# A change to a kernel

A Trainium2 kernel in Tile for eight cores. Each change is traced through the code before it is run; then its result is given, and at the end why.

## The inputs

From the reference program:

~~~python
kernel_name = 'mk_seq_preln_d2_jaxref_r8_a04901'
~~~

The reference program's inputs, by name, type and shape, before any split over the cores:

~~~text
L0_attn_x: bfloat16 [4, 512, 256]
L0_attn_W_q: bfloat16 [256, 256]
L0_attn_W_k: bfloat16 [256, 256]
L0_attn_W_v: bfloat16 [256, 256]
L0_attn_W_o: bfloat16 [256, 256]
L0_ffn_Wr: bfloat16 [256, 12]
L0_ffn_br: bfloat16 [12]
L0_ffn_w1: bfloat16 [12, 256, 640]
L0_ffn_b1: bfloat16 [12, 640]
L0_ffn_w2: bfloat16 [12, 640, 256]
L0_ffn_b2: bfloat16 [12, 256]
L0_ffn_Wp1: bfloat16 [256, 128]
L0_ffn_bp1: bfloat16 [128]
L0_ffn_Wp2: bfloat16 [128, 1]
L0_ffn_bp2: bfloat16 [1]
L1_attn_kv_k: bfloat16 [32, 128, 256]
L1_attn_kv_v: bfloat16 [32, 128, 256]
L1_attn_Wq: bfloat16 [256, 256]
L1_attn_Wo: bfloat16 [256, 256]
L1_ffn_gate_w: bfloat16 [8, 256]
L1_ffn_w_gate: bfloat16 [8, 256, 176]
L1_ffn_w_up: bfloat16 [8, 256, 176]
L1_ffn_w_down: bfloat16 [8, 176, 256]
L1_ffn_shgate_w: bfloat16 [256]
L1_ffn_shw_gate: bfloat16 [256, 352]
L1_ffn_shw_up: bfloat16 [256, 352]
L1_ffn_shw_down: bfloat16 [352, 256]
~~~

## The kernel

This version passes the check below. Parts that the changes do not touch are left out, as marked.

~~~python
import numpy as np
import concourse.bass as bass
import concourse.tile as tile
from concourse import mybir
from concourse.masks import make_identity
from contextlib import ExitStack
BF = mybir.dt.bfloat16
HF = mybir.dt.float16
F32 = mybir.dt.float32
I32 = mybir.dt.int32
ACT = mybir.ActivationFunctionType
OP = mybir.AluOpType
AX = mybir.AxisListType
GROUP = [list(range(8))]
NH = 1760
NT = 14
Z_MIN, Z_MAX = 1e-25, 1e32
def input_shard_spec():
    return {"L0_attn_x": ("core_a", None, None)}
def kernel(tc, ins, outs):
    nc = tc.nc
    PE, V, A, G = nc.tensor, nc.vector, nc.scalar, nc.gpsimd
    ins = {k: v[tuple(slice(None) for _ in v.shape)] for k, v in ins.items()}
    x = ins["L0_attn_x"]
    out = outs[0][:, :, :]
    with ExitStack() as es:
        pf = es.enter_context(tc.psum_pool(name="pf", bufs=1))
        F = lambda s, d, n: pf.tile(s, d, name=n, tag="f", bufs=1)
# ... lines 29 to 33 left out
        sp = es2.enter_context(tc.sbuf_pool(name="a0", bufs=1))
        kvp = es2.enter_context(tc.sbuf_pool(name="kvp", bufs=1))
        A.preload_act_table_set("natural_log_exp_and_others")
        quarter = nc.sync.snap(nc.sync.partition_id() % 4)
        xb = early.tile([128, 4, 2, 256], BF, name="xb")
        xo = x.rearrange("g (c p) d -> c p g d", p=128)
        for j in range(4):
            idx = quarter if j == 0 else nc.sync.snap((quarter + j) % 4)
            nc.sync.dma_start(out=xb[:, j, :, :], in_=xo[bass.ds(idx, 1)].rearrange("o p g d -> p (o g) d"))
        def load(name, shape, src, eng=nc.sync, dtype=BF, pool=None):
            t = (pool or wp).tile(shape, dtype, name=name)
            eng.dma_start(out=t[:], in_=src)
            return t
# ... lines 47 to 54 left out
        SYNC = mybir.DependencyInfo(mybir.DependencyClass.Sync, mybir.DependencyReason.DATA)
        def big(out_, in_):
            d = nc.sync.dma_start(out=out_, in_=in_)
            if len(bulk) >= 3:
                tc.add_manual_dep(d.ins, bulk[-3].ins.name, SYNC)
            if held:
                tc.add_manual_dep(d.ins, held.pop().ins.name, SYNC)
            bulk.append(d)
        held = []
        def hold(inst):
            held[:] = [inst]
        def load_kv(dst, src, c):
            t = kvp.tile([128, 4, 256], BF, name="kv", tag="kv", bufs=8)
            big(t[:], src[:, c * 4:(c + 1) * 4, :])
            dst[c] = t
        def load_w(e):
            w1[e] = wp.tile([128, 2, 640], BF, name=f"w1_{e}")
            big(w1[e][:], kt2(ins["L0_ffn_w1"][e]))
            w2[e] = wp.tile([128, 5, 256], BF, name=f"w2_{e}")
            big(w2[e][:], ins["L0_ffn_w2"][e].rearrange("(t p) h -> p t h", p=128))
# ... lines 75 to 92 left out
        idf = const.tile([128, 128], F32, name="idf")
        make_identity(nc, idf[:])
        idb = const.tile([128, 128], BF, name="idb")
        G.tensor_copy(idb[:], idf[:])
        idh = const.tile([128, 128], HF, name="idh")
        idi = G.tensor_copy(idh[:], idf[:])
        onesf = const.tile([128, 128], F32, name="onesf")
        V.memset(onesf[:], 1.0)
        epst = const.tile([128, 1], F32, name="epst")
        V.memset(epst[:], 1e-5)
        parm = const.tile([128, 2], F32, name="parm")
        V.reduce_sum(parm[:], idf[:].rearrange("p (a b d) -> p b a d", b=2, d=16), axis=AX.XY)
        sel9f = const.tile([9, NT * 128], BF, name="sel9f")
        vp = wp.tile([128, 32, 16, 32], BF, name="vp")
        with tc.issue_after(idi.ins):
            G.memset(sel9f[:], 1.0)
            G.affine_select(out=sel9f[:, 0:1408].rearrange("k (e i) -> k e i", e=8), in_=sel9f[:, 0:1408].rearrange("k (e i) -> k e i", e=8),
                            compare_op=OP.is_equal, fill=0.0, base=0, pattern=[[-1, 8], [0, 176]], channel_multiplier=1)
            G.affine_select(out=sel9f[:, 1408:1792], in_=sel9f[:, 1408:1792],
                            compare_op=OP.is_equal, fill=0.0, base=-8, pattern=[[0, 384]], channel_multiplier=1)
            for c in range(4):
                G.memset(vp[:, c * 8:(c + 1) * 8, :, 16:32], 1.0)
        def rstd(var, n, pool, nm):
            ln = pool.tile([128, n, 1], F32, name=f"ln{nm}")
            A.activation(ln[:], var, ACT.Ln, bias=epst[:])
            rs = pool.tile([128, n, 1], F32, name=f"rs{nm}")
            ex = A.activation(rs[:], ln[:], ACT.Exp, scale=-0.5)
            return rs, ex
        def ln_stats(xs, pool, nm):
            n = len(xs)
            mv = pool.tile([128, n, 2], F32, name=f"mv{nm}")
            for i, xx in enumerate(xs):
                st = pool.tile([128, 6], F32, name=f"st{nm}{i}")
                V.bn_stats(st[:], xx)
                V.bn_aggr(mv[:, i, :], st[:])
            return mv
        def ln_apply(xs, outs_, mv, pool, nm, act_from=99):
            n = len(xs)
            rs, ex = rstd(mv[:, :, 1:2], n, pool, nm)
            if act_from < n:
                nb = pool.tile([128, n, 1], F32, name=f"nb{nm}")
                V.scalar_tensor_tensor(nb[:], mv[:, :, 0:1], -1.0, rs[:], OP.mult, OP.mult)
            for i, xx in enumerate(xs):
                if i < act_from:
                    V.tensor_scalar(outs_[i], xx, mv[:, i, 0:1], rs[:, i, :], OP.subtract, OP.mult)
                else:
                    A.activation(outs_[i], xx, ACT.Identity, bias=nb[:, i, :], scale=rs[:, i, :])
            return ex
        kT1 = act.tile([128, 2, 4096], BF, name="kT1")
        mine8 = act.tile([8, 128], F32, name="mine8")
        wp2b = act.tile([128, 128], F32, name="wp2b")
        thr = act.tile([128, 1], F32, name="thr")
        vbase = nc.vector.snap((nc.vector.partition_id() // 4) * 4)
        x1 = act.tile([128, 2, 256], F32, name="x1")
        x2 = act.tile([128, 2, 256], F32, name="x2")
        acc = act.tile([128, 2, 256], F32, name="acc")
        xTb = act.tile([128, 2, 2, 128], HF, name="xTb")
        mwf = act.tile([128, 2, 12], F32, name="mwf")
        mwT = act.tile([12, 2, 128], HF, name="mwT")
        qe = act.tile([128, 2, 2, 2, 128], HF, name="qe")
        b1T = act.tile([128, 60], F32, name="b1T")
        wqT = act.tile([128, 2, 256], BF, name="wqT")
        woT = act.tile([128, 2, 256], BF, name="woT")
        g9 = act.tile([128, 2, 9], F32, name="g9")
        wp1f = act.tile([128, 2, 128], F32, name="wp1f")
        on = act.tile([128, 2, 256], HF, name="on")
        x4 = act.tile([128, 2, 256], BF, name="x4")
        def moe_up(g, ph):
            hrs = [act.tile([128, 5, 128], HF, name="hr", tag="hr", bufs=12) for _ in range(12)]
# ... lines 162 to 189 left out
        def moe(g, ph, py):
            def relu(hr, t, src, e):
                bb = b1T[:, e * 5 + t:e * 5 + t + 1]
                V.tensor_scalar(hr[:, t, :], src, bb, 0.0, OP.add, OP.max)
            def up(dst, e, t):
                for k in range(2):
                    PE.matmul(dst, w1[e][:, k, t * 128:(t + 1) * 128], xTb[:, g, k, :], start=(k == 0), stop=(k == 1))
            def scale_add(src, e):
                if e == 0:
                    V.tensor_scalar(acc[:, g, :], src, mwf[:, g, e:e + 1], None, OP.mult)
                else:
                    V.scalar_tensor_tensor(acc[:, g, :], src, mwf[:, g, e:e + 1], acc[:, g, :], OP.mult, OP.add)
            prev = None
            for e in range(13):
                if e < 12:
                    hr = act.tile([128, 5, 128], HF, name="hr", tag="hr", bufs=12)
                    hp = ph([128, 4, 128], F32, "hp")
                    for t in range(4):
                        up(hp[:, t, :], e, t)
# ... lines 209 to 213 left out
                if e < 12:
                    up(yp[:, 256:384], e, 4)
                if prev is not None:
                    for t in range(5):
                        PE.matmul(yp[:, 0:256], prev[:, t, :], w2[e - 1][:, t, :], start=(t == 0), stop=(t == 4))
                if e == 12:
                    PE.matmul(yp[:, 256:512], mwT[:, g, :], b2[:], start=True, stop=True)
                yield
                if e < 12:
                    relu(hr, 4, yp[:, 256:384], e)
                if prev is not None:
                    scale_add(yp[:, 0:256], e - 1)
                if e == 12:
# ... lines 227 to 230 left out
        def gate_q(g, pt_, sp, idle):
            pT = pt_([128, 2], F32, "pT")
            for k in range(2):
                PE.matmul(pT[:, k:k + 1], acc[:, g, k * 128:(k + 1) * 128], onesf[:, 0:1], start=True, stop=True)
            yield
            pTs = sp.tile([128, 2], F32, name=f"pTs{g}")
            V.tensor_scalar(pTs[:], pT[:], 1.0 / 512.0, None, OP.mult)
            yield
            z1 = pt_([1, 128], F32, "z1")
            for k in range(2):
                PE.matmul(z1[:], pTs[:, k:k + 1], wp1f[:, k, :], start=(k == 0), stop=(k == 1))
            yield
            zm = sp.tile([1, 128], F32, name=f"zm{g}")
            V.scalar_tensor_tensor(zm[:], bp1[:], 0.25, z1[:], OP.mult, OP.add)
            yield
            zall = sp.tile([8, 128], F32, name=f"zall{g}")
            with tc.collective(replica_groups=GROUP, shared_outs=[zall[:]], sems=1) as cc:
                (recv,) = cc.sems
                cc.remote_dma_broadcast_einops(zall[:], zm[:], remote_sem=recv, repeat="R p f -> S (R p) f")
                cc.wait_inc(recv, 16, acquire=[zall[:]])
            xs = sp.tile([128, 256], F32, name=f"xs{g}")
            V.tensor_add(xs[:], acc[:, g, :], x1[:, g, :])
            for _ in range(idle):
                yield
            zb = pt_([128, 128], F32, "zb")
            gate_mm.append(PE.matmul(zb[:], mine8[:], zall[:], start=True, stop=True))
            yield
            zs = sp.tile([128, 128], F32, name=f"zs{g}")
            gp = sp.tile([128, 1], F32, name=f"gp{g}")
            V.scalar_tensor_tensor(zs[:], zb[:], 0.0, wp2b[:], OP.max, OP.mult, accum_out=gp[:])
            V.tensor_scalar(gp[:], gp[:], thr[:], -0.8, OP.is_gt, OP.mult)
            V.scalar_tensor_tensor(x2[:, g, :], acc[:, g, :], gp[:], xs[:], OP.mult, OP.add)
            mv = ln_stats([x2[:, g, :]], sp, f"c{g}")
            yield
            yield
            xn2 = sp.tile([128, 256], HF, name=f"xn2{g}")
            ln_apply([x2[:, g, :]], [xn2[:]], mv, sp, f"c{g}")
            yield
            tp = pt_([128, 2, 128], HF, "tpx")
            for k in range(2):
                PE.transpose(tp[:, k, :], xn2[:, k * 128:(k + 1) * 128], idh[:])
            yield
            xT2 = sp.tile([128, 2, 128], HF, name=f"xT2{g}")
            V.tensor_copy(xT2[:], tp[:])
            yield
            qp = pt_([128, 2, 128], F32, "qp")
            for hf in range(2):
                for k in range(2):
                    PE.matmul(qp[:, hf, :], wqT[:, k, hf * 128:(hf + 1) * 128], xT2[:, k, :], start=(k == 0), stop=(k == 1))
            yield
            V.tensor_scalar(qe[:, g, :, 0, :], qp[:], parm[:, 0:1], None, OP.mult)
            if g == 0:
                A.activation(qe[:, g, :, 1, :], qp[:], ACT.Copy, scale=parm[:, 1:2])
            else:
                V.tensor_scalar(qe[:, g, :, 1, :], qp[:], parm[:, 1:2], None, OP.mult)
            yield
        def ffn(g, ph, sp, tail):
            tp = ph([128, 2, 128], HF, "tpo")
            for k in range(2):
                PE.transpose(tp[:, k, :], on[:, g, k * 128:(k + 1) * 128], idh[:])
            yield
            onT = sp.tile([128, 2, 128], HF, name="onT")
            V.tensor_copy(onT[:], tp[:])
            yield
            xp = ph([128, 256], F32, "xp")
            for k in range(2):
                PE.matmul(xp[:], onT[:, k, :], woT[:, k, :], start=(k == 0), stop=(k == 1))
            yield
            x3 = sp.tile([128, 256], F32, name="x3")
            V.tensor_add(x3[:], xp[:], x2[:, g, :])
            mv = ln_stats([x3[:]], sp, "d")
            yield
            yield
            xn3 = sp.tile([128, 256], F32, name="xn3")
            ex = ln_apply([x3[:]], [xn3[:]], mv, sp, "d")
            yield
            tp = ph([128, 2, 128], F32, "tpf")
            for k in range(2):
                PE.transpose(tp[:, k, :], xn3[:, k * 128:(k + 1) * 128], idf[:])
            yield
            xTb3 = sp.tile([128, 2, 128], HF, name="xTb3")
            xTf = sp.tile([128, 2, 128], F32, name="xTf")
            V.tensor_copy(xTf[:], tp[:])
            V.tensor_copy(xTb3[:], tp[:])
            yield
            lp = ph([128, 9], F32, "lp")
            for k in range(2):
                PE.matmul(lp[:], xTf[:, k, :], g9[:, k, :], start=(k == 0), stop=(k == 1))
            yield
            lg = sp.tile([128, 9], F32, name="lg")
            V.tensor_copy(lg[:], lp[:])
            m8 = sp.tile([128, 8], F32, name="m8")
            V.max(m8[:], lg[:, 0:8])
            nm = sp.tile([128, 1], F32, name="nm")
            V.tensor_scalar(nm[:], m8[:, 0:1], -1.0, None, OP.mult)
            cf = sp.tile([128, 8], F32, name="cf")
            V.tensor_scalar(cf[:], lg[:, 0:8], m8[:, 1:2], None, OP.is_ge)
            yield
            yield
            ex = sp.tile([128, 8], F32, name="ex")
            exi = A.activation(ex[:], lg[:, 0:8], ACT.Exp, bias=nm[:])
            if tail:
                with tc.issue_after(exi.ins):
                    A.preload_act_table_set("silu_and_others")
            sg = sp.tile([128, 1], F32, name="sg")
            A.activation(sg[:], lg[:, 8:9], ACT.Tanh, scale=0.5)
            s2 = sp.tile([128, 1], F32, name="s2")
            V.scalar_tensor_tensor(cf[:], ex[:], 1.0, cf[:], OP.mult, OP.mult, accum_out=s2[:])
            V.reciprocal(s2[:], s2[:])
            cmb = sp.tile([128, 9], HF, name="cmb")
            w = 1.0 if tail else 0.5
            V.tensor_scalar(cmb[:, 0:8], cf[:], s2[:], w, OP.mult, OP.mult)
            V.tensor_scalar(cmb[:, 8:9], sg[:], 0.5 * w, 0.5 * w, OP.mult, OP.add)
            yield
            ctp = ph([9, 128], HF, "ctp")
            PE.transpose(ctp[:], cmb[:], idh[:])
            yield
            cT = sp.tile([9, 128], HF, name="cT")
            V.tensor_copy(cT[:], ctp[:])
            yield
            cbs = sp.tile([128, NT, 128], HF, name="cbs")
            for c in range(4):
                n = min(4, NT - c * 4)
                cb = ph([128, n, 128], F32, "cb")
                for i in range(n):
                    PE.matmul(cb[:, i, :], sel9f[:, (c * 4 + i) * 128:(c * 4 + i + 1) * 128], cT[:], start=True, stop=True)
                yield
                V.tensor_copy(cbs[:, c * 4:c * 4 + n, :], cb[:])
                yield
            h3 = sp.tile([128, NT, 128], HF, name="h3")
            step = 2 if tail else 1
            for t0 in range(0, NT, step):
                gu = ph([128, 2, step, 128], F32, "gu")
                rs = [128 if t0 + i < 13 else 96 for i in range(step)]
                for i in range(step):
                    t = t0 + i
                    cs = slice(t * 128, t * 128 + rs[i])
                    for k in range(2):
                        PE.matmul(gu[0:rs[i], 0, i, :], wg[:, k, cs], xTb3[:, k, :], start=(k == 0), stop=(k == 1))
                    for k in range(2):
                        PE.matmul(gu[0:rs[i], 1, i, :], wu[:, k, cs], xTb3[:, k, :], start=(k == 0), stop=(k == 1))
                yield
                parts = [(0, step, rs[0])] if len(set(rs)) == 1 else [(0, 1, 128), (1, 2, 96)]
                for a, b, r in parts:
                    sl = slice(t0 + a, t0 + b)
                    th_ = sp.tile([128, 2, 128], HF, name="th", tag="th", bufs=3)
                    if tail:
                        A.activation(th_[0:r, a:b, :], gu[0:r, 0, a:b, :], ACT.Silu)
                        V.tensor_mul(h3[0:r, sl, :], th_[0:r, a:b, :], gu[0:r, 1, a:b, :])
                    else:
                        A.activation(th_[0:r, a:b, :], gu[0:r, 0, a:b, :], ACT.Tanh, scale=0.5)
                        h1 = sp.tile([128, 2, 128], HF, name="h1", tag="h1", bufs=2)
                        V.scalar_tensor_tensor(h1[0:r, a:b, :], th_[0:r, a:b, :], 1.0, gu[0:r, 0, a:b, :], OP.add, OP.mult)
                        V.tensor_mul(h3[0:r, sl, :], h1[0:r, a:b, :], gu[0:r, 1, a:b, :])
                    V.tensor_mul(h3[0:r, sl, :], h3[0:r, sl, :], cbs[0:r, sl, :])
                yield
            yo = ph([128, 256], F32, "yo")
            for t in range(NT):
                r = 128 if t < 13 else 96
                PE.matmul(yo[:], h3[0:r, t, :], wd[0:r, t, :], start=(t == 0), stop=(t == NT - 1))
                if t in (4, 9):
                    yield
                    yield
            yield
            V.tensor_add(x4[:, g, :], yo[:], x3[:])
            yield
        def send(g):
            ev = sp.tile([128, 8, 256], BF, name="ev")
            with tc.collective(replica_groups=GROUP, shared_outs=[ev[:]], sems=1) as cc:
                (recv,) = cc.sems
                cc.remote_dma_broadcast_einops(ev[:], x4[:, g, :], remote_sem=recv, repeat="R p f -> S p R f")
                cc.wait_inc(recv, 16, acquire=[ev[:]])
            ov = out.rearrange("(a b) (c p) d -> b p a c d", b=2, p=128)
            for a in range(2):
                nc.sync.dma_start(out=ov[g, :, a], in_=ev[:, a * 4:(a + 1) * 4, :])
        with tc.psum_pool(name="pre", bufs=1) as ps:
            T = lambda shape, dt, name: ps.tile(shape, dt, name=name, tag="t", bufs=2)
            M = lambda shape, dt, name: ps.tile(shape, dt, name=name, tag="m", bufs=3)
            K = lambda shape, dt, name: ps.tile(shape, dt, name=name, tag="k", bufs=2)
            xn = sp.tile([128, 2, 4, 256], HF, name="xn")
            for g in range(2):
                xs_ = [xb[:, j, g, :] for j in range(4)]
                mv = ln_stats(xs_, sp, f"a{g}")
                ln_apply(xs_, [xn[:, g, j, :] for j in range(4)], mv, sp, f"a{g}", act_from=2)
            wT = {}
            for nm, w in (("q", wq), ("k", wk), ("v", wv)):
# ... lines 417 to 420 left out
                wT[nm] = sp.tile([128, 2, 256], BF, name=f"w{nm}T")
                A.copy(wT[nm][:], tp[:])
            wa = sp.tile([128, 2, 256], HF, name="wa")
            wvo = sp.tile([128, 2, 256], HF, name="wvo")
            for dst, l, r in ((wa, wT["q"], wT["k"]), (wvo, wT["v"], wo)):
                mp = M([128, 2, 256], F32, "mpw")
                for d in range(2):
                    for e in range(2):
                        PE.matmul(mp[:, d, :], l[:, e, d * 128:(d + 1) * 128], r[:, e, :], start=(e == 0), stop=(e == 1))
                A.copy(dst[:], mp[:])
            wrf = sp.tile([128, 2, 12], F32, name="wrf")
            brf = sp.tile([1, 12], F32, name="brf")
            brb = sp.tile([128, 12], F32, name="brb")
            st = sp.tile([128, 2, 24], F32, name="stt")
            def ktrans(c):
                for k in range(2):
                    ktp = K([128, 512], BF, "ktp")
                    for j in range(4):
                        PE.transpose(ktp[:, j * 128:(j + 1) * 128], kraw[c][:, j, k * 128:(k + 1) * 128], idb[:])
                    if k == 0 or c < 4:
                        A.copy(kT1[:, k, c * 512:(c + 1) * 512], ktp[:])
                    else:
                        V.tensor_copy(kT1[:, k, c * 512:(c + 1) * 512], ktp[:])
            def l0(g):
                xnT = sp.tile([128, 2, 512], HF, name=f"xnT{g}")
                tp = T([128, 2, 4, 128], HF, "tpx")
                for k in range(2):
                    for j in range(4):
                        PE.transpose(tp[:, k, j, :], xn[:, g, j, k * 128:(k + 1) * 128], idh[:])
                V.tensor_copy(xnT[:, 0, :], tp[:, 0, :, :].rearrange("p j t -> p (j t)"))
                A.copy(xnT[:, 1, :], tp[:, 1, :, :].rearrange("p j t -> p (j t)"))
                yield
                qp = M([128, 2, 128], F32, "qp0")
# ... lines 454 to 456 left out
                q2 = sp.tile([128, 2, 128], HF, name=f"q2{g}")
# ... lines 458 to 462 left out
                nmx = sp.tile([128, 1], F32, name=f"nmx{g}")
                V.reduce_max(nmx[:], s[:], axis=AX.X)
                V.tensor_scalar(nmx[:], nmx[:], -1.0 / 16.0, None, OP.mult)
                p0 = sp.tile([128, 4, 128], HF, name=f"p0{g}")
                zz = sp.tile([128, 1], F32, name=f"zz{g}")
                A.activation(p0[:].rearrange("p j t -> p (j t)"), s[:], ACT.Exp, bias=nmx[:], scale=1.0 / 16.0, accum_out=zz[:])
                rz = sp.tile([128, 1], F32, name=f"rz{g}")
                V.reciprocal(rz[:], zz[:])
                yield
                tp = T([128, 4, 128], HF, "tpp")
                for j in range(4):
                    PE.transpose(tp[:, j, :], p0[:, j, :], idh[:])
                pT0 = sp.tile([128, 4, 128], HF, name=f"pT0{g}")
                V.tensor_copy(pT0[:], tp[:])
# ... lines 477 to 481 left out
                oxs = sp.tile([128, 2, 128], HF, name=f"oxs{g}")
# ... lines 483 to 489 left out
                xn1 = sp.tile([128, 256], F32, name=f"xn1{g}")
# ... lines 491 to 495 left out
                xTf = sp.tile([128, 2, 128], F32, name=f"xTf0{g}")
# ... lines 497 to 502 left out
                lg = sp.tile([128, 12], F32, name=f"lg0{g}")
                V.tensor_add(lg[:], lp[:], brb[:])
                m8 = sp.tile([128, 8], F32, name=f"m80{g}")
                V.max(m8[:], lg[:])
                nm = sp.tile([128, 1], F32, name=f"nm0{g}")
                V.tensor_scalar(nm[:], m8[:, 0:1], -1.0, None, OP.mult)
                ex = sp.tile([128, 12], F32, name=f"ex0{g}")
                z = sp.tile([128, 1], F32, name=f"z0{g}")
                A.activation(ex[:], lg[:], ACT.Exp, bias=nm[:], accum_out=z[:])
                V.tensor_scalar(st[:, g, 12:24], lg[:], m8[:, 2:3], None, OP.is_ge)
                rz2 = sp.tile([128, 1], F32, name=f"rz2{g}")
                V.reciprocal(rz2[:], z[:])
                V.tensor_scalar(ex[:], ex[:], -1.0, None, OP.add)
                sl = sp.tile([128, 12], F32, name=f"sl0{g}")
                A.activation(sl[:], ex[:], ACT.Exp, scale=rz2[:])
                s3 = sp.tile([128, 1], F32, name=f"s3{g}")
# ... lines 519 to 550 left out
            mine = sp.tile([1, 24], F32, name="mine")
            every = sp.tile([8, 24], F32, name="every")
# ... lines 553 to 567 left out
            web = sp.tile([128, 12], F32, name="web")
            V.tensor_scalar(web[:], wps[:, 12:24], 1.0, None, OP.max)
            V.reciprocal(web[:], web[:])
            V.tensor_mul(web[:], web[:], wps[:, 0:12])
            for g in range(2):
                V.tensor_mul(mwf[:, g, :], st[:, g, 12:24], web[:])
            def vcopy(c):
                G.tensor_copy(vp[:, c * 4:(c + 1) * 4, :, 0:16], vraw[c][:].rearrange("p t (h d) -> p t h d", d=16))
            def prep():
                V.tensor_copy(wp1f[:], wp1[:])
                row = sp.tile([1, 264], F32, name="row")
                V.memset(row[:, 0:8], 0.0)
                V.memset(row[:, bass.ds(vbase, 4)], 1.0)
                V.tensor_copy(row[:, 8:136], wp2[:])
                V.tensor_scalar(row[:, 136:137], bp2[:], -1.0, float(np.log(7.0 / 3.0)), OP.mult, OP.add)
                tp = T([128, 129], F32, "tpg")
                PE.matmul(tp[:], onesf[0:1, :], row[:, 8:137], start=True, stop=True)
                V.tensor_copy(wp2b[:], tp[:, 0:128])
                V.tensor_copy(thr[:], tp[:, 128:129])
                tp = T([8, 128], F32, "tpm")
                PE.matmul(tp[:], row[:, 0:8], onesf[0:1, :], start=True, stop=True)
                V.tensor_copy(mine8[:], tp[:])
                yield
                for c in range(4):
                    vcopy(c)
                for dst, w in ((wqT, wq1), (woT, wo1)):
                    tp = T([128, 2, 256], BF, "tpw1")
                    for jt in range(2):
# ... lines 596 to 600 left out
                for k in range(2):
                    PE.transpose(tp[:, k, 0:8], gw[:, k * 128:(k + 1) * 128], idb[0:8, 0:8])
                    PE.transpose(tp[:, k, 8:9], shg[:, k * 128:(k + 1) * 128], idb[0:1, 0:1])
                V.tensor_copy(g9[:], tp[:, :, 0:9])
                yield
            mtp = T([12, 2, 128], F32, "mtp")
            for g in range(2):
                PE.transpose(mtp[:, g, :], mwf[:, g, :], idf[:])
            V.tensor_copy(mwT[:], mtp[:])
            moe_down(0, hrs, K)
            for _ in prep():
                pass
            moe_b = moe(1, F, F)
            done = object()
# ... lines 615 to 626 left out
        sp = es.enter_context(tc.sbuf_pool(name="a3", bufs=1, reuse_waits="tile"))
        fw = es.enter_context(tc.sbuf_pool(name="fw", bufs=1, reuse_waits="tile"))
        wg = fw.tile([128, 2, NH], BF, name="wg")
        wu = fw.tile([128, 2, NH], BF, name="wu")
        for e in range(8):
            big(wg[:, :, e * 176:(e + 1) * 176], kt2(ins["L1_ffn_w_gate"][e]))
            big(wu[:, :, e * 176:(e + 1) * 176], kt2(ins["L1_ffn_w_up"][e]))
        big(wg[:, :, 1408:], kt2(ins["L1_ffn_shw_gate"]))
        big(wu[:, :, 1408:], kt2(ins["L1_ffn_shw_up"]))
        wd = fw.tile([128, NT, 256], BF, name="wd")
        big(wd[:, 0:11, :], ins["L1_ffn_w_down"].rearrange("e h d -> (e h) d").rearrange("(t p) d -> p t d", p=128))
        big(wd[:, 11:13, :], ins["L1_ffn_shw_down"][0:256].rearrange("(t p) d -> p t d", p=128))
        big(wd[0:96, 13, :], ins["L1_ffn_shw_down"][256:352])
        with tc.psum_pool(name="pS", bufs=1, reuse_waits="tile") as ps, \
                tc.manual_schedule(engines={mybir.EngineType.PE, mybir.EngineType.Activation, mybir.EngineType.DVE}):
            og = {}
            def scores(g, hg, kq):
                hf, par = hg // 2, hg % 2
                s = [ps.tile([128, 2, 512], F32, name="s", tag="s", bufs=3) for _ in range(2)]
                for kk in range(4):
                    kt = kq * 4 + kk
                    for j in range(4):
                        PE.matmul(s[j // 2][:, j % 2, kk * 128:(kk + 1) * 128], kT1[j * 32:(j + 1) * 32, hf, kt * 128:(kt + 1) * 128],
                                  qe[j * 32:(j + 1) * 32, g, hf, par, :], start=True, stop=True, tile_position=(j * 32, 0))
                return s
            def expo(s):
                p = sp.tile([128, 2, 512], BF, name="p", tag="p", bufs=6)
                A.activation(p[:], s[:], ACT.Exp, scale=0.25)
                return p
            def pv(g, hg, kq, p):
                hf, par = hg // 2, hg % 2
                if kq == 0:
                    og[g, hg] = ps.tile([128, 128], F32, name="og", tag="og", bufs=1)
                o = og[g, hg]
                for kk in range(4):
                    kt = kq * 4 + kk
                    for j in range(4):
                        PE.matmul(o[j * 32:(j + 1) * 32, :], vp[:, kt, hf * 8 + 2 * j + par, :], p[j // 2][:, j % 2, kk * 128:(kk + 1) * 128],
                                  start=(kt == 0), stop=(kt == 31), tile_position=(0, j * 32))
            osbs = {}
            okc = sp.tile([128, 2, 2], F32, name="okc")
            V.memset(okc[:], 0.0)
            def check(g, zr, hgs):
                t = sp.tile([128, 16], F32, name="okt", tag="okt", bufs=2)
                n = 4 * len(hgs)
                V.tensor_scalar(t[:, 0:n], zr, 1.0 / Z_MAX, None, OP.is_ge)
                V.scalar_tensor_tensor(t[:, 0:n], zr, 1.0 / Z_MIN, t[:, 0:n], OP.is_le, OP.mult, accum_out=okc[:, g, hgs[-1] // 3:hgs[-1] // 3 + 1] if g else okc[:, 0, 0:1])
            def exact(g):
                for hf in range(2):
                    for par in range(2):
                        for j in range(4):
                            h = hf * 8 + 2 * j + par
                            rows = slice(j * 32, (j + 1) * 32)
                            def sc(c):
                                s = F([128, 512], F32, "xs")
                                PE.matmul(s[:], qe[rows, g, hf, par, :], kT1[rows, hf, c * 512:(c + 1) * 512],
                                          start=True, stop=True, tile_position=(j * 32, 0))
                                return s
                            mx = sp.tile([128, 8], F32, name="xmx", tag="xmx", bufs=1)
                            for c in range(8):
                                V.reduce_max(mx[:, c:c + 1], sc(c)[:], axis=AX.X)
                            nb = sp.tile([128, 1], F32, name="xnb", tag="xnb", bufs=1)
                            V.reduce_max(nb[:], mx[:], axis=AX.X)
                            V.tensor_scalar(nb[:], nb[:], -0.25, None, OP.mult)
                            os_ = sp.tile([128, 17], F32, name="xos", tag="xos", bufs=1)
                            for c in range(8):
                                s = sc(c)
                                p = sp.tile([128, NT, 128], BF, name="cbs")
                                A.activation(p[:, 0:4, :].rearrange("p a q -> p (a q)"), s[:], ACT.Exp, bias=nb[:], scale=0.25)
                                tp = F([128, 4, 128], BF, "xt")
                                for a in range(4):
                                    PE.transpose(tp[:, a, :], p[:, a, :], idb[:])
                                pT = sp.tile([128, NT, 128], BF, name="h3")
                                V.tensor_copy(pT[:, 0:4, :], tp[:])
                                o = F([128, 17], F32, "xo")
                                for a in range(4):
                                    PE.matmul(o[:], pT[:, a, :], vp[:, c * 4 + a, h, 0:17], start=(a == 0), stop=(a == 3))
                                if c == 0:
                                    V.tensor_copy(os_[:], o[:])
                                else:
                                    V.tensor_add(os_[:], o[:], os_[:])
                            V.reciprocal(nb[:], os_[:, 16:17])
                            V.tensor_scalar(on[:, g, h * 16:(h + 1) * 16], os_[:, 0:16], nb[:], None, OP.mult)
            def take(g, hg, kq):
                if kq == 7:
                    osbs[hg] = sp.tile([128, 128], F32, name="osb", tag="osb", bufs=4)
                    V.tensor_copy(osbs[hg][:], og[g, hg][:])
            def norm(g, ph, hgs):
                n = len(hgs)
                ot = ph([128, n, 4, 32], F32, "ot")
                for i, hg in enumerate(hgs):
                    PE.transpose(ot[:, i, :, :].rearrange("p h d -> p (h d)"), osbs[hg][:], idf[:])
                yield
                zr = sp.tile([128, 4, 4, 1], F32, name="zr", tag="zr", bufs=2)
                V.reciprocal(zr[:, 0:n], ot[:, :, :, 16:17])
                check(g, zr[:, 0:n].rearrange("p a b o -> p (a b o)"), hgs)
                for i, hg in enumerate(hgs):
                    V.tensor_mul(on[:, g, :].rearrange("p (f j b d) -> p f b j d", f=2, j=4, b=2)[:, hg // 2, hg % 2], ot[:, i, :, 0:16],
                                 zr[:, i].to_broadcast([128, 4, 16]))
                yield
            def filler():
                yield from moe_b
                yield from gate_q(1, F, act, 5)
            def later():
                yield from norm(0, F, (0, 1, 2, 3))
                yield from ffn(0, F, sp, False)
                send(0)
                yield
                yield from norm(1, F, (0, 1, 2))
            units = [(g, hg, kq) for g in range(2) for hg in range(4) for kq in range(8)]
            fill = filler()
            s = scores(*units[0])
            p = [expo(s[0]), expo(s[1])]
            for u, unit in enumerate(units):
                if u == 31:
                    for _ in fill:
                        pass
                if u == 32:
                    fill = later()
                if u + 1 < len(units):
                    s = scores(*units[u + 1])
                next(fill, done)
                pv(*unit, p)
                take(*unit)
                if u + 1 < len(units):
                    p = [expo(s[0])]
                    next(fill, done)
                    p.append(expo(s[1]))
                else:
                    for _ in fill:
                        pass
        with tc.psum_pool(name="pt4", bufs=6, reuse_waits="tile") as ps:
            W = lambda s, d, n: ps.tile(s, d, name=n, tag="f4", bufs=6)
            for _ in norm(1, W, (3,)):
                pass
            tot = W([1, 4], F32, "tot")
            PE.matmul(tot[:], onesf[:, 0:1], okc[:].rearrange("p a b -> p (a b)"), start=True, stop=True)
            ts = sp.tile([1, 4], F32, name="ts")
            cnt = sp.tile([1, 1], F32, name="cnt")
            V.tensor_scalar(ts[:], tot[:], 1.0, 0.0, OP.mult, OP.add, accum_out=cnt[:])
            call = sp.tile([8, 1], F32, name="call")
            with tc.collective(replica_groups=GROUP, shared_outs=[call[:]], sems=1) as cc:
                (recv,) = cc.sems
                cc.remote_dma_broadcast_einops(call[:], cnt[:], remote_sem=recv, repeat="R p f -> S (R p) f")
                cc.wait_inc(recv, 16, acquire=[call[:]])
            for _ in ffn(1, W, sp, True):
                pass
        send(1)
        with tc.psum_pool(name="pt5", bufs=3, reuse_waits="tile") as ps:
            W = lambda s, d, n: ps.tile(s, d, name=n, tag="f5", bufs=3)
            tot = W([1, 1], F32, "tot8")
            PE.matmul(tot[:], call[:], onesf[0:8, 0:1], start=True, stop=True)
            flag = sp.tile([1, 1], I32, name="flag")
            V.tensor_scalar(flag[:], tot[:], 8 * 4096 - 0.5, None, OP.is_lt)
            reg = nc.values_load(flag[0:1, 0:1], min_val=0, max_val=1)
            with tc.If(reg > 0):
                for g in range(2):
                    exact(g)
                    for _ in ffn(g, W, sp, False):
                        pass
                    send(g)
~~~

## The check

Each version is built for the chip and then run in the instruction-level simulator with its race detector on. The run must end, and the outputs must be finite and agree with the reference within bounds. A version can fail by a data race, a semaphore race, a deadlock, NaN or inf, wrong values, a read of memory that it has not written, or a refusal by the build. The simulator fills memory that was never written with NaN and refuses most reads of bytes that still belong to an earlier tile. Tile gives a tile its slot at its first write; tiles of one tag take their slots in the order in which the code first writes them, while other ready work may be reordered; a deadlock over slots is found when the kernel is built.

## Change 1, to the kernel above

~~~diff
--- before.py
+++ after.py
@@ -14,6 +14,7 @@
 GROUP = [list(range(8))]
 NH = 1760
 NT = 14
+NDUMMY = 90
 Z_MIN, Z_MAX = 1e-25, 1e32
 def input_shard_spec():
     return {"L0_attn_x": ("core_a", None, None)}
@@ -284,7 +285,7 @@
             else:
                 V.tensor_scalar(qe[:, g, :, 1, :], qp[:], parm[:, 1:2], None, OP.mult)
             yield
-        def ffn(g, ph, sp, tail):
+        def ffn(g, ph, sp):
             tp = ph([128, 2, 128], HF, "tpo")
             for k in range(2):
                 PE.transpose(tp[:, k, :], on[:, g, k * 128:(k + 1) * 128], idh[:])
@@ -328,17 +329,14 @@
             yield
             yield
             ex = sp.tile([128, 8], F32, name="ex")
-            exi = A.activation(ex[:], lg[:, 0:8], ACT.Exp, bias=nm[:])
-            if tail:
-                with tc.issue_after(exi.ins):
-                    A.preload_act_table_set("silu_and_others")
+            A.activation(ex[:], lg[:, 0:8], ACT.Exp, bias=nm[:])
             sg = sp.tile([128, 1], F32, name="sg")
             A.activation(sg[:], lg[:, 8:9], ACT.Tanh, scale=0.5)
             s2 = sp.tile([128, 1], F32, name="s2")
             V.scalar_tensor_tensor(cf[:], ex[:], 1.0, cf[:], OP.mult, OP.mult, accum_out=s2[:])
             V.reciprocal(s2[:], s2[:])
             cmb = sp.tile([128, 9], HF, name="cmb")
-            w = 1.0 if tail else 0.5
+            w = 0.5
             V.tensor_scalar(cmb[:, 0:8], cf[:], s2[:], w, OP.mult, OP.mult)
             V.tensor_scalar(cmb[:, 8:9], sg[:], 0.5 * w, 0.5 * w, OP.mult, OP.add)
             yield
@@ -358,7 +356,7 @@
                 V.tensor_copy(cbs[:, c * 4:c * 4 + n, :], cb[:])
                 yield
             h3 = sp.tile([128, NT, 128], HF, name="h3")
-            step = 2 if tail else 1
+            step = 1
             for t0 in range(0, NT, step):
                 gu = ph([128, 2, step, 128], F32, "gu")
                 rs = [128 if t0 + i < 13 else 96 for i in range(step)]
@@ -374,14 +372,10 @@
                 for a, b, r in parts:
                     sl = slice(t0 + a, t0 + b)
                     th_ = sp.tile([128, 2, 128], HF, name="th", tag="th", bufs=3)
-                    if tail:
-                        A.activation(th_[0:r, a:b, :], gu[0:r, 0, a:b, :], ACT.Silu)
-                        V.tensor_mul(h3[0:r, sl, :], th_[0:r, a:b, :], gu[0:r, 1, a:b, :])
-                    else:
-                        A.activation(th_[0:r, a:b, :], gu[0:r, 0, a:b, :], ACT.Tanh, scale=0.5)
-                        h1 = sp.tile([128, 2, 128], HF, name="h1", tag="h1", bufs=2)
-                        V.scalar_tensor_tensor(h1[0:r, a:b, :], th_[0:r, a:b, :], 1.0, gu[0:r, 0, a:b, :], OP.add, OP.mult)
-                        V.tensor_mul(h3[0:r, sl, :], h1[0:r, a:b, :], gu[0:r, 1, a:b, :])
+                    A.activation(th_[0:r, a:b, :], gu[0:r, 0, a:b, :], ACT.Tanh, scale=0.5)
+                    h1 = sp.tile([128, 2, 128], HF, name="h1", tag="h1", bufs=2)
+                    V.scalar_tensor_tensor(h1[0:r, a:b, :], th_[0:r, a:b, :], 1.0, gu[0:r, 0, a:b, :], OP.add, OP.mult)
+                    V.tensor_mul(h3[0:r, sl, :], h1[0:r, a:b, :], gu[0:r, 1, a:b, :])
                     V.tensor_mul(h3[0:r, sl, :], h3[0:r, sl, :], cbs[0:r, sl, :])
                 yield
             yo = ph([128, 256], F32, "yo")
@@ -663,7 +657,7 @@
                     for j in range(4):
                         PE.matmul(o[j * 32:(j + 1) * 32, :], vp[:, kt, hf * 8 + 2 * j + par, :], p[j // 2][:, j % 2, kk * 128:(kk + 1) * 128],
                                   start=(kt == 0), stop=(kt == 31), tile_position=(0, j * 32))
-            osbs = {}
+            osbs, xp1 = {}, []
             okc = sp.tile([128, 2, 2], F32, name="okc")
             V.memset(okc[:], 0.0)
             def check(g, zr, hgs):
@@ -709,30 +703,41 @@
                             V.tensor_scalar(on[:, g, h * 16:(h + 1) * 16], os_[:, 0:16], nb[:], None, OP.mult)
             def take(g, hg, kq):
                 if kq == 7:
-                    osbs[hg] = sp.tile([128, 128], F32, name="osb", tag="osb", bufs=4)
-                    V.tensor_copy(osbs[hg][:], og[g, hg][:])
+                    osbs[g, hg] = sp.tile([128, 128], F32, name="osb", tag="osb", bufs=4)
+                    V.tensor_copy(osbs[g, hg][:], og[g, hg][:])
             def norm(g, ph, hgs):
                 n = len(hgs)
                 ot = ph([128, n, 4, 32], F32, "ot")
                 for i, hg in enumerate(hgs):
-                    PE.transpose(ot[:, i, :, :].rearrange("p h d -> p (h d)"), osbs[hg][:], idf[:])
+                    PE.transpose(ot[:, i, :, :].rearrange("p h d -> p (h d)"), osbs[g, hg][:], idf[:])
                 yield
                 zr = sp.tile([128, 4, 4, 1], F32, name="zr", tag="zr", bufs=2)
                 V.reciprocal(zr[:, 0:n], ot[:, :, :, 16:17])
-                check(g, zr[:, 0:n].rearrange("p a b o -> p (a b o)"), hgs)
                 for i, hg in enumerate(hgs):
                     V.tensor_mul(on[:, g, :].rearrange("p (f j b d) -> p f b j d", f=2, j=4, b=2)[:, hg // 2, hg % 2], ot[:, i, :, 0:16],
                                  zr[:, i].to_broadcast([128, 4, 16]))
+                check(g, zr[:, 0:n].rearrange("p a b o -> p (a b o)"), hgs)
                 yield
             def filler():
                 yield from moe_b
                 yield from gate_q(1, F, act, 5)
             def later():
                 yield from norm(0, F, (0, 1, 2, 3))
-                yield from ffn(0, F, sp, False)
+                yield from ffn(0, F, sp)
                 send(0)
                 yield
+                while (1, 2) not in osbs:
+                    yield
                 yield from norm(1, F, (0, 1, 2))
+                tp = F([128, 128], HF, "tpo0")
+                PE.transpose(tp[:], on[:, 1, 0:128], idh[:])
+                yield
+                onT0 = sp.tile([128, 128], HF, name="onT0")
+                V.tensor_copy(onT0[:], tp[:])
+                yield
+                xp1.append(F([128, 256], F32, "xp1"))
+                PE.matmul(xp1[0][:], onT0[:], woT[:, 0, :], start=True, stop=False)
+                yield
             units = [(g, hg, kq) for g in range(2) for hg in range(4) for kq in range(8)]
             fill = filler()
             s = scores(*units[0])
@@ -752,6 +757,8 @@
                     p = [expo(s[0])]
                     next(fill, done)
                     p.append(expo(s[1]))
+                    if u == len(units) - 2:
+                        A.preload_act_table_set("natural_log_exp_and_others")
                 else:
                     for _ in fill:
                         pass
@@ -759,6 +766,92 @@
             W = lambda s, d, n: ps.tile(s, d, name=n, tag="f4", bufs=6)
             for _ in norm(1, W, (3,)):
                 pass
+            tp = W([128, 128], HF, "tpo")
+            PE.transpose(tp[:], on[:, 1, 128:256], idh[:])
+            onT = sp.tile([128, 2, 128], HF, name="onT")
+            V.tensor_copy(onT[:, 1, :], tp[:])
+            PE.matmul(xp1[0][:], onT[:, 1, :], woT[:, 1, :], start=False, stop=True)
+            x3 = sp.tile([128, 256], F32, name="x3")
+            V.tensor_add(x3[:], xp1[0][:], x2[:, 1, :])
+            mv = ln_stats([x3[:]], sp, "d")
+            xn3 = sp.tile([128, 256], F32, name="xn3")
+            ex = ln_apply([x3[:]], [xn3[:]], mv, sp, "d")
+            with tc.issue_after(ex.ins):
+                A.preload_act_table_set("silu_and_others")
+            tp = W([128, 2, 128], F32, "tpf")
+            for k in range(2):
+                PE.transpose(tp[:, k, :], xn3[:, k * 128:(k + 1) * 128], idf[:])
+            xTb3 = sp.tile([128, 2, 128], HF, name="xTb3")
+            xTf = sp.tile([128, 2, 128], F32, name="xTf")
+            V.tensor_copy(xTb3[:], tp[:])
+            V.tensor_copy(xTf[:], tp[:])
+            h3 = sp.tile([128, NT, 128], HF, name="h3")
+            def hidden(t0):
+                gu = W([128, 2, 2, 128], F32, "gu")
+                rs = [128 if t0 + i < 13 else 96 for i in range(2)]
+                for w, half in ((wg, 0), (wu, 1)):
+                    for i in range(2):
+                        cs = slice((t0 + i) * 128, (t0 + i) * 128 + rs[i])
+                        for k in range(2):
+                            PE.matmul(gu[0:rs[i], half, i, :], w[:, k, cs], xTb3[:, k, :], start=(k == 0), stop=(k == 1))
+                for a, b, r in ([(0, 2, 128)] if rs[1] == 128 else [(0, 1, 128), (1, 2, 96)]):
+                    th_ = sp.tile([128, 2, 128], HF, name="th", tag="th", bufs=4)
+                    A.activation(th_[0:r, a:b, :], gu[0:r, 0, a:b, :], ACT.Silu)
+                    V.tensor_mul(h3[0:r, t0 + a:t0 + b, :], th_[0:r, a:b, :], gu[0:r, 1, a:b, :])
+            hidden(0)
+            lp = W([128, 9], F32, "lp")
+            for k in range(2):
+                PE.matmul(lp[:], xTf[:, k, :], g9[:, k, :], start=(k == 0), stop=(k == 1))
+            lg = sp.tile([128, 10], F32, name="lgt")
+            V.tensor_copy(lg[:, 0:9], lp[:])
+            m8 = sp.tile([128, 8], F32, name="m8")
+            V.max(m8[:], lg[:, 0:8])
+            V.tensor_sub(lg[:, 9:10], m8[:, 1:2], m8[:, 0:1])
+            sg = sp.tile([128, 2], F32, name="sgt")
+            A.activation(sg[:], lg[:, 8:10], ACT.Tanh, scale=0.5)
+            V.tensor_scalar(sg[:], sg[:], 0.5, 0.5, OP.mult, OP.add)
+            wd1 = sp.tile([128, 1], F32, name="wd1")
+            V.tensor_scalar(wd1[:], sg[:, 1:2], -2.0, 1.0, OP.mult, OP.add)
+            cf = sp.tile([128, 2, 8], F32, name="cft")
+            V.tensor_scalar(cf[:, 0, :], lg[:, 0:8], m8[:, 0:1], wd1[:], OP.is_ge, OP.mult)
+            V.tensor_scalar(cf[:, 1, :], lg[:, 0:8], m8[:, 1:2], sg[:, 1:2], OP.is_ge, OP.mult)
+            cmb = sp.tile([128, 9], HF, name="cmb")
+            V.tensor_add(cmb[:, 0:8], cf[:, 0, :], cf[:, 1, :])
+            V.tensor_copy(cmb[:, 8:9], sg[:, 0:1])
+            hidden(2)
+            hidden(4)
+            ctp = W([9, 128], HF, "ctp")
+            PE.transpose(ctp[:], cmb[:], idh[:])
+            cT = sp.tile([9, 128], HF, name="cT")
+            V.tensor_copy(cT[:], ctp[:])
+            cbs = sp.tile([128, NT, 128], HF, name="cbs")
+            def weigh(c):
+                n = min(4, NT - c * 4)
+                cb = W([128, n, 128], F32, "cb")
+                for i in range(n):
+                    PE.matmul(cb[:, i, :], sel9f[:, (c * 4 + i) * 128:(c * 4 + i + 1) * 128], cT[:], start=True, stop=True)
+                A.copy(cbs[:, c * 4:c * 4 + n, :], cb[:])
+            def scale(t0, t1):
+                r = 128 if t0 < 13 else 96
+                V.tensor_mul(h3[0:r, t0:t1, :], h3[0:r, t0:t1, :], cbs[0:r, t0:t1, :])
+            hidden(6)
+            weigh(0)
+            hidden(8)
+            weigh(1)
+            scale(0, 4)
+            hidden(10)
+            weigh(2)
+            scale(4, 8)
+            hidden(12)
+            weigh(3)
+            scale(8, 12)
+            scale(12, 13)
+            scale(13, 14)
+            yo = W([128, 256], F32, "yo")
+            for t in range(NT):
+                r = 128 if t < 13 else 96
+                PE.matmul(yo[:], h3[0:r, t, :], wd[0:r, t, :], start=(t == 0), stop=(t == NT - 1))
+            V.tensor_add(x4[:, 1, :], yo[:], x3[:])
             tot = W([1, 4], F32, "tot")
             PE.matmul(tot[:], onesf[:, 0:1], okc[:].rearrange("p a b -> p (a b)"), start=True, stop=True)
             ts = sp.tile([1, 4], F32, name="ts")
@@ -769,8 +862,9 @@
                 (recv,) = cc.sems
                 cc.remote_dma_broadcast_einops(call[:], cnt[:], remote_sem=recv, repeat="R p f -> S (R p) f")
                 cc.wait_inc(recv, 16, acquire=[call[:]])
-            for _ in ffn(1, W, sp, True):
-                pass
+            dm = ps.tile([128, 128], F32, name="dm", tag="dm", bufs=1)
+            for _ in range(NDUMMY):
+                PE.matmul(dm[:], idh[:], idh[:], start=True, stop=True)
         send(1)
         with tc.psum_pool(name="pt5", bufs=3, reuse_waits="tile") as ps:
             W = lambda s, d, n: ps.tile(s, d, name=n, tag="f5", bufs=3)
@@ -782,6 +876,6 @@
             with tc.If(reg > 0):
                 for g in range(2):
                     exact(g)
-                    for _ in ffn(g, W, sp, False):
+                    for _ in ffn(g, W, sp):
                         pass
                     send(g)
~~~

### Trace

1. The hunks in order.
- `NDUMMY = 90` is added.
- `ffn` loses `tail`: weight fixed at `w = 0.5`, `step = 1`, Tanh form only.
- `osbs` is keyed by `(g, hg)`; `xp1` is a new list.
- `norm` calls `check` after the multiplies.
- `later` waits for `(1, 2)`, then adds `tpo0`, `onT0` and an open accumulation `xp1` in tag `f` (pool `pf`, one bank).
- A table preload comes after `expo` of the last unit.
- The `pt4` block gets a written-out tail for g=1: `f4` tiles, `th` with `bufs=4`, and new SBUF names `lgt`, `sgt`, `wd1`, `cft`.
- The `call` collective moves behind that tail, followed by a `dm` bank and 90 matmuls.
- The call in the `If` drops its last argument.

2. `ffn` without `tail`. The silu form is (tanh(g/2)+1)·g·u, twice silu(g)·u. `w = 0.5` gives `cmb[:, 0:8]` half weight, and `cmb[:, 8:9]` = 0.25·tanh + 0.25 = 0.5·sigmoid. These equal the former `tail=False` values. With `step = 1`, `rs` has one entry, so `parts` is `[(0, 1, rs[0])]` and t0=13 uses 96 rows. Both remaining callers, `later` and the `If`, pass three arguments.

3. `osbs` keys. Writer: `osbs[g, hg]` in `take` at kq == 7. Readers: `norm(0, F, (0,1,2,3))`, `norm(1, F, (0,1,2))` and `norm(1, W, (3,))`. Unit indices: (0,3,7)=31, (1,2,7)=55, (1,3,7)=63. The tag has four slots. Tile (1,0), written at u=39, needs the slot of (0,0), last read by the transposes at u=32. It is free by then.

4. Does `later` reach its additions at legal points, and does the `while` end? Yields in `ffn`: 14 through `cT`, 8 for `cbs`, 28 for the fourteen `gu`, 5 around `yo`, 1 after `x4`; that makes 56. With 2 from `norm(0)` and 1 after `send(0)`, the total is 59. Each unit from 32 takes two `next` calls, so u=61 holds calls 59 and 60. Call 60 tests `(1, 2) not in osbs`, false since u=55, and issues the `ot` transposes. Call 61 (u=62) does the multiplies and `check`, call 62 the `tpo0` transpose, call 63 (u=63) the `onT0` copy. After `take(1,3,7)`, the loop `for _ in fill` runs the `xp1` matmul. Nothing loops for ever.

5. Slots of tag `f` (one) under manual order. `ot` needs `yo` released, whose last reader `V.tensor_add(x4...)` stands earlier on VectorE. `tpo0` needs `ot` released, read last by the multiplies of call 61, also earlier. `xp1` needs `tpo0` released by the copy of call 63. Every wait points backward in program order, so no cycle arises on these lines.

6. Is `on` complete when half of it is transposed? The view `(f j b d)` puts f=0 in columns 0 to 127, filled by hg 0 and 1. `norm(1, F, (0,1,2))` precedes the transpose of `on[:, 1, 0:128]`. Columns 128 to 255 need hg 2 and hg 3; hg 3 comes from `norm(1, W, (3,))`, ahead of the transpose of `on[:, 1, 128:256]`. The halves pair with `woT[:, 0, :]` and `woT[:, 1, :]`, as k did in `ffn`.

7. The accumulation is open across two pools: `start=True, stop=False`, then `start=False, stop=True`. Could another write clear its has_written bits? The Trainium skill's PSUM page makes the cleared region the whole bank times the written quadrants, and says 2-byte transposes clear too. `xp1` lives in `pf`, opened outside. Between the two matmuls every PE output is in `f4` or `dm`, and the next `F` tile is in `exact`. The second matmul adds where the first set bits, on the same 256 columns and 128 partitions. Only then does VectorE read `xp1` for `x3`.

8. PSUM space. In `pS`, `s` takes 3·2 banks, `og` 1 and `pf` 1, which is 8. In `pt4`, `f4` takes 6, `dm` 1 and `pf` 1, again 8. `gu` is 2·2·128·4 = 2048 bytes, exactly one bank.

9. `hidden(t0)` by hand. t0=0: four groups in the bank, each closed before the next starts; a later `start=True` clears bits but not finished data. t0=6: columns 768 to 1023. t0=12: rs = [128, 96], columns 1536:1664 and 1664:1760, and 1760 = NH. The parts (0,1,128) and (1,2,96) write `h3[0:128, 12:13]` and `h3[0:96, 13:14]`. Rows 96 to 127 of slice 13 are read nowhere: `scale(13, 14)` has r=96 and `yo` reads `h3[0:96, 13]`.

10. Gating. `lg[:, 9:10]` = m2−m1, written before Tanh reads `lg[:, 8:10]`. Then `sg[:, 1]` = sigmoid(m2−m1) = w2, and `wd1` = 1−2·w2. The top expert gets (1−2·w2)+w2 = 1−w2; the second gets w2. That is the top-two softmax the old tail computed. The shared weight is `sg[:, 0]`, a full sigmoid, matching the plain `Silu`. The pointer scalars `m8`, `wd1` and `sg` are all fp32, so the shared-dtype rule holds.

11. `cbs` coverage. weigh(0..3) fills slices 0–3, 4–7, 8–11, 12–13. Each `scale` follows its `weigh`: (0,4), (4,8), (8,12), (12,13), (13,14). All fourteen slices are scaled once. `A.copy` reads PSUM and writes fp16 SBUF, which ScalarE may do. `onT[:, 0, :]` is unwritten, but only `onT[:, 1, :]` is read.

12. `f4` order: ot, tpo, tpf, gu0, lp, gu2, gu4, ctp, gu6, cb0, gu8, cb1, gu10, cb2, gu12, cb3, yo, tot. The seventh, gu4, needs one of the six before it released, such as `ot` by `norm`. cb0 needs four of the nine before it released, such as ot, tpo, tpf and gu0, the last by its Silu and multiply. yo needs eleven of the sixteen before it released, such as those up to gu8, whose readers need only `th`. Each release depends on earlier lines, so no slot cycle appears.

13. `th` is asked with `bufs=3` in `ffn` and `bufs=4` in the tail. Does this mixed count harm? With either count the users release in order: Silu, then the multiply. The seven `hidden` calls create eight tiles, each freed by its own multiply. What the builder does with two counts for one tag is not shown; it remains a small build risk. Other SBUF growth is under 1 KiB and the total cannot be formed.

14. `dm`: 90 fp16 matmuls of `idh` by `idh` into a bank of its own, all on TensorE, whose matmuls complete in program order. Nobody reads it; the values are finite.

15. `check` moved: `zr` is not overwritten by the multiplies, and `okc` slots [0,0], [1,0], [1,1] keep their writers, all before the `tot` matmul. `call` and `send(1)` keep their relative order, with separate `sems=1` blocks and `shared_outs`.

16. Preloads. The one at u=62 stands behind both `expo` calls of unit 63, and Ln and Exp come next. The silu preload follows the layer-norm Exp. Tanh after that preload was already used by the old tail. In the `If`, Exp needs another set; the Trainium skill's ScalarE page says the back end puts a load before activations needing one.

17. Weighing. No certain fault was found. The riskiest new access is the accumulation held open in `xp1` over the pool change; it is closed by `pf` being the outer pool and no `F` tile coming until `exact`. Left over are the two `bufs` counts of `th` and unseen SBUF totals, both build matters. The version is forecast to pass.

Verdict before the run: it passes the check (chance of passing: 80 in 100).

### Result

The version was refused by the build.

~~~text
AssertionError: In a pool, same tags must have the same bufs, align_bytes and offset, but bufs 4 != 3 or align_bytes 32 != 32 or offset None != None for th
~~~

## Trying a fix

Step 13 of the trace names this fault: tag `th` of pool `sp` is asked with `bufs=3` in `ffn` and, by change 1, with `bufs=4` in `hidden`. The message's 4 != 3 is that pair. One count is needed; raising `ffn` keeps the tail's four slots.

~~~diff
--- before.py
+++ after.py
@@ -372,5 +372,5 @@
                 for a, b, r in parts:
                     sl = slice(t0 + a, t0 + b)
-                    th_ = sp.tile([128, 2, 128], HF, name="th", tag="th", bufs=3)
+                    th_ = sp.tile([128, 2, 128], HF, name="th", tag="th", bufs=4)
                     A.activation(th_[0:r, a:b, :], gu[0:r, 0, a:b, :], ACT.Tanh, scale=0.5)
                     h1 = sp.tile([128, 2, 128], HF, name="h1", tag="h1", bufs=2)
~~~

Both requests for `th` now give four slots, and other printed tags agree in their counts, such as `h1`, `osb`, `zr`, `okt`, `p`, `f` and `f4`. The fourth slot costs 512 bytes per partition, which could only matter if SBUF is nearly full; left-out lines hide that total. More slots add no slot wait. A fault behind the assertion, in the open `xp1` sum or the new tail, remains possible but unlikely. Chance of passing: 84 in 100.

The patched version passed the check.

The run confirms that one count for `th` lets the version build and pass; the patched version was not run on a chip. The patch cures the fault for the check, adds no ordering and keeps all of the change. It gives up 512 bytes per partition for a fourth slot that `ffn` did not ask for. Setting 3 in `hidden` would be another place to mend, at the price of the tail's fourth slot.

## Why change 1 failed

The rule is the builder's: in one pool, all tiles of a tag share one set of slots, so each request for the tag has to give the same count, alignment and offset. Slots that would rotate safely do not excuse a mismatch. Before the change `th` was requested on a single printed line, inside `ffn`, which served the tail as well, so there was no second count to disagree with.

On a chip. The build refuses this version, so no program exists and nothing reaches a chip.

The trace in hindsight. Step 13 went wrong. It found the right pair of counts, then reasoned about release order "With either count" and left the disagreement as "a small build risk". That treated it as open whether one tag can carry two counts. The printed `sp` passed to `ffn` and used by `hidden` is the same pool, and `ffn(0, F, sp)` is traced before `hidden(0)`, so the clash is met on every build.

Step 17 then ranked that contradiction below the open accumulation in `xp1`, and the forecast of a pass at 80 followed. Other counts hold on recount: the 59 yields of step 4, the eight `th` tiles of step 13, and the `f4` order of step 12, with `gu4` seventh and `yo` seventeenth. The patched version passed with only the count changed, so no second fault showed in the check.

To carry over. When more than one line requests a tag from the same pool, for instance because a change copies a helper's body, compare `bufs`, `align_bytes` and `offset` over all of those requests. A mismatch is refused by the build, however safely the slots would rotate.
